# A change to a kernel

A Trainium2 kernel in Tile for eight cores. Each change is traced through the code before it is run; then its result is given, and at the end why.

## The inputs

From the reference program:

~~~python
kernel_name = 'mk_decoder_preln_d1_seqx_r4_fae1e5'
~~~

The reference program's inputs, by name, type and shape, before any split over the cores:

~~~text
x: bfloat16 [2, 1024, 256]
ctx_768: bfloat16 [2, 154, 192]
L0_attn_Wq: bfloat16 [256, 256]
L0_attn_bq: bfloat16 [256]
L0_attn_Wk: bfloat16 [256, 256]
L0_attn_bk: bfloat16 [256]
L0_attn_Wv: bfloat16 [256, 256]
L0_attn_bv: bfloat16 [256]
L0_attn_Wo: bfloat16 [256, 256]
L0_attn_bo: bfloat16 [256]
L0_xattn_w_q: bfloat16 [256, 1024]
L0_xattn_w_k: bfloat16 [192, 1024]
L0_xattn_w_v: bfloat16 [192, 1024]
L0_xattn_w_o: bfloat16 [1024, 256]
L0_xattn_b_o: bfloat16 [256]
L0_ffn_w_router: bfloat16 [16, 256]
L0_ffn_gate_up_proj: bfloat16 [16, 256, 1024]
L0_ffn_down_proj: bfloat16 [16, 512, 256]
L0_ffn_w_gate: bfloat16 [512, 256]
L0_ffn_w_up: bfloat16 [512, 256]
L0_ffn_w_down: bfloat16 [256, 512]
~~~

## The kernel

This version passes the check below.

~~~python
import concourse.bass as bass
import concourse.tile as tile
from concourse import mybir
from concourse.libnrt import PhysicalAddress, logical_to_physical_core_id
from concourse.kernels.custom_comms.operand import get_peer_info
ACT = mybir.ActivationFunctionType
ALU = mybir.AluOpType
AX = mybir.AxisListType
F32, F16, BF = mybir.dt.float32, mybir.dt.float16, mybir.dt.bfloat16
C = 64
def input_shard_spec():
    return {"x": ("core_a", None, None), "ctx_768": ("core_a", None, None)}
def kernel(tc, ins, outs):
    nc = tc.nc
    from contextlib import ExitStack
    with ExitStack() as es:
        body(nc, tc, ins, outs[0], es)
def body(nc, tc, ins, out, es):
    V, S, G, T, SP = nc.vector, nc.scalar, nc.gpsimd, nc.tensor, nc.sync
    cst = es.enter_context(tc.sbuf_pool(name="cst", bufs=1))
    wk = es.enter_context(tc.sbuf_pool(name="wk", bufs=2))
    ps = es.enter_context(tc.psum_pool(name="ps", bufs=2))
    front_cm = tc.sbuf_pool(name="front", bufs=1)
    front = front_cm.__enter__()
    NE_ = 8
    n_ = [0]
    def sb(shape, dt, name):
        return cst.tile(shape, dt, name=name)
    def fr(shape, dt, name):
        return front.tile(shape, dt, name=name)
    def tmp(shape, dt, tag, bufs=2):
        n_[0] += 1
        return wk.tile(shape, dt, name=f"{tag}_{n_[0]}", tag=tag, bufs=bufs)
    def ftmp(shape, dt, tag, bufs=2):
        n_[0] += 1
        return front.tile(shape, dt, name=f"{tag}_{n_[0]}", tag=tag, bufs=bufs)
    def psS(shape=(128, 1024), dt=F32):
        n_[0] += 1
        return ps.tile(list(shape), dt, name=f"S{n_[0]}", tag="S", bufs=2)
    def psM(shape=(128, 512), dt=F32):
        n_[0] += 1
        return ps.tile(list(shape), dt, name=f"M{n_[0]}", tag="M", bufs=2)
    def psA(shape=(128, 512), dt=F32):
        n_[0] += 1
        return ps.tile(list(shape), dt, name=f"A{n_[0]}", tag="A", bufs=2)
    x = ins["x"][0]
    x_all = fr([128, 8, 256], BF, "x_all")
    xq = fr([128, 2, 256], BF, "xq")
    xqv = x.rearrange("(t p j) d -> j p t d", p=128, j=4)
    def load_x(i, n):
        SP.dma_start(out=x_all[:, i:i + n, :], in_=x[128 * i:128 * (i + n)].rearrange("(t p) d -> p t d", p=128))
    def loadw(name, rows, cols, nm, al=None):
        k = rows // 128
        w = (al or sb)([128, k, cols], BF, nm)
        SP.dma_start(out=w[:], in_=ins[name].rearrange("(k p) n -> p k n", p=128))
        return w
    jv = S.partition_id() % 4
    load_x(0, 1)
    S.dma_start(out=xq[:, 0, :], in_=xqv[bass.ds(jv, 1), :, 0, :].rearrange("a p d -> (a p) d"))
    load_x(1, 2)
    Wq_ = loadw("L0_attn_Wq", 256, 256, "Wq_", fr)
    S.dma_start(out=xq[:, 1, :], in_=xqv[bass.ds(jv, 1), :, 1, :].rearrange("a p d -> (a p) d"))
    bq = fr([128, 2], BF, "bq")
    SP.dma_start(out=bq[:], in_=ins["L0_attn_bq"].rearrange("(t p) -> p t", p=128), allow_slow_non_contiguous=True)
    Wk_ = loadw("L0_attn_Wk", 256, 256, "Wk_", fr)
    Wv_ = loadw("L0_attn_Wv", 256, 256, "Wv_", fr)
    load_x(3, 1)
    bv = fr([128, 2], BF, "bv")
    SP.dma_start(out=bv[:], in_=ins["L0_attn_bv"].rearrange("(t p) -> p t", p=128), allow_slow_non_contiguous=True)
    ctx = ins["ctx_768"][0]
    cx0 = fr([128, 192], BF, "cx0")
    cx1 = fr([128, 192], BF, "cx1")
    SP.dma_start(out=cx0[:], in_=ctx[0:128, :])
    SP.dma_start(out=cx1[0:26, :], in_=ctx[128:154, :])
    wk2 = fr([128, 2, 1024], BF, "wk2")
    wv2 = fr([128, 2, 1024], BF, "wv2")
    def load_w2(w, nm):
        SP.dma_start(out=w[:, 0, :], in_=ins[nm][0:128, :])
        SP.dma_start(out=w[0:64, 1, :], in_=ins[nm][128:192, :])
    load_x(4, 2)
    load_x(6, 2)
    load_w2(wk2, "L0_xattn_w_k")
    load_w2(wv2, "L0_xattn_w_v")
    def ones_select(shape, dt, name, sels):
        t = sb(shape, dt, name)
        G.memset(t[:], 1.0)
        for pat, base, cm, op in sels:
            G.affine_select(out=t[:], in_=t[:], pattern=pat, compare_op=op, fill=0.0, base=base, channel_multiplier=cm)
        return t
    idh = ones_select([128, 128], F16, "idh", [([[1, 128]], 0, -1, ALU.is_equal)])
    mhalf = sb([128, 2], F32, "mhalf")
    G.memset(mhalf[:], -0.5)
    epst = sb([128, 1], F32, "epst")
    V.memset(epst[:], 1e-5)
    S.preload_act_table_set("natural_log_exp_and_others")
    wz = fr([128, 512], BF, "wz")
    V.memset(wz[:], 0.0)
    zs = psS([128, 512])
    for _ in range(12):
        T.matmul(zs[:], lhsT=wz[:, 0:128], rhs=wz[:], start=True, stop=True)
    idb = ones_select([128, 128], BF, "idb", [([[1, 128]], 0, -1, ALU.is_equal)])
    hm = ones_select([128, 8, 32], F16, "hm", [([[-16, 8], [0, 32]], 0, 1, ALU.is_ge),
                                               ([[16, 8], [0, 32]], 15, -1, ALU.is_ge)])
    wide = sb([128, 33, 4], BF, "wide")
    G.memset(wide[:], 1.0)
    G.affine_select(out=wide[:], in_=wide[:], pattern=[[4, 33], [1, 4]], compare_op=ALU.is_ge, fill=0.0,
                    base=0, channel_multiplier=-1)
    for w in (wk2, wv2):
        G.memset(w[64:128, 1, :], 0.0)
    def ln_stats(xt, mv, dep=None):
        st = tmp([128, 6], F32, "st")
        i = V.bn_stats(out=st[:], in_=xt)
        if dep is not None:
            after(i, dep)
        V.bn_aggr(out=mv, in_=st[:])
        return i
    def rstd_of(var, n, tag, act=False, dep=None):
        r = tmp([128, n], F32, tag + "r", 4)
        if act:
            l = tmp([128, n], F32, tag + "l", 4)
            i = S.activation(l[:], var, ACT.Ln, bias=epst[:])
            if dep is not None:
                after(i, dep)
            S.activation(r[:], l[:], ACT.Exp, scale=-0.5)
            return r
        v = tmp([128, n], F32, tag + "v", 4)
        V.tensor_scalar(out=v[:], in0=var, scalar1=1e-5, scalar2=None, op0=ALU.add)
        G.tensor_tensor(out=r[:], in0=v[:], in1=mhalf[:, 0:n], op=ALU.pow)
        return r
    KZ = sb([128, 8, 2, 128], F16, "KZ")
    KRf = sb([128, 1280], F16, "KRf")
    KR = KRf[:, 0:1024].rearrange("p (g a n) -> p g a n", g=4, a=2)
    V2 = sb([128, 16, 65], F16, "V2")
    VR = sb([128, 4, 4, 65], F16, "VR")
    def prep_ctx():
        cT = fr([128, 2, 154], BF, "cT")
        G.memset(cT[64:128, 1, :], 0.0)
        pt = psM([128, 2, 256], BF)
        T.transpose(pt[:, 0, 0:128], cx0[:, 0:128], idb[:])
        T.transpose(pt[0:64, 1, 0:128], cx0[:, 128:192], idb[:])
        T.transpose(pt[:, 0, 128:154], cx1[0:26, 0:128], idb[0:26, 0:26])
        T.transpose(pt[0:64, 1, 128:154], cx1[0:26, 128:192], idb[0:26, 0:26])
        V.tensor_copy(cT[:, 0, :], pt[:, 0, 0:154])
        V.tensor_copy(cT[0:64, 1, :], pt[0:64, 1, 0:154])
        cT4 = fr([128, 2, 4, 32], BF, "cT4")
        G.memset(cT4[:], 0.0)
        for i in range(4):
            G.tensor_copy(cT4[:, :, i, 0:26], cT[:, :, 128:154])
        yield
        G.memset(KZ[:], 0.0)
        G.memset(KRf[:], 0.0)
        for g in range(4):
            pk = psM([128, 2, 256])
            for mm in range(2):
                m = 2 * g + mm
                for k in range(2):
                    T.matmul(pk[:, mm, 0:154], lhsT=wk2[:, k, 128 * m:128 * m + 128], rhs=cT[:, k, :], start=k == 0, stop=k == 1)
            ks = ftmp([128, 2, 154], F16, "ks")
            S.copy(ks[:], pk[:, :, 0:154])
            for e in range(2):
                rows = slice(64 * e, 64 * e + 64)
                G.tensor_copy(KZ[rows, 2 * g:2 * g + 2, e, :], ks[rows, :, 0:128])
                b = 256 * g + 32 * e
                G.tensor_copy(KRf[rows, b:b + 384].rearrange("p (a n) -> p a n", a=2)[:, :, 0:26], ks[rows, :, 128:154])
            yield
        G.memset(VR[:], 0.0)
        G.memset(V2[:, :, 64:65], 1.0)
        for i in range(4):
            G.memset(VR[32 * i:32 * i + 26, :, i, 64:65], 1.0)
        for c in range(2):
            cs = slice(512 * c, 512 * c + 512)
            pv1 = psM([128, 512])
            for k in range(2):
                T.matmul(pv1[:], lhsT=cT[:, k, 0:128], rhs=wv2[:, k, cs], start=k == 0, stop=k == 1)
            S.copy(V2[:, 8 * c:8 * c + 8, 0:64], pv1[:].rearrange("p (h d) -> p h d", d=64))
            yield
            pv2 = psM([128, 512])
            for k in range(2):
                T.matmul(pv2[:], lhsT=cT4[:, k].rearrange("p a b -> p (a b)"), rhs=wv2[:, k, cs], start=k == 0, stop=k == 1)
            for i in range(4):
                rows = slice(32 * i, 32 * i + 32)
                (S.copy if c else V.tensor_copy)(VR[rows, 2 * c:2 * c + 2, i, 0:64],
                              pv2[rows, :].rearrange("p (g i d) -> p g i d", g=2, i=4)[:, :, i, :])
            yield
    xnT = fr([128, 2, 1024], F16, "xnT")
    xqT = fr([128, 2, 256], F16, "xqT")
    KT = fr([128, 2, 1024], F16, "KT")
    QB = fr([128, 2, 8, 256], F16, "QB")
    Va = fr([128, 8, 16, 17], F16, "Va")
    bqf = sb([128, 2], F32, "bqf")
    def after(inst, dep):
        tc.add_manual_dep(inst.ins, dep.ins.name, mybir.DependencyInfo(
            mybir.DependencyClass.NoSync, mybir.DependencyReason.DATA), reason="order")
    def xt_of(i):
        return x_all[:, i, :] if i < 8 else xq[:, i - 8, :]
    def front_stats(grp, dep=None, adep=None):
        m = tmp([128, 2, 2], F32, "mv", 5)
        for a, i in enumerate(grp):
            ln_stats(xt_of(i), m[:, a, :], dep)
        return m, rstd_of(m[:, :, 1], 2, "ln1", True, adep)
    def front_xT(i, a, mr, psf, cp):
        m, r = mr
        xn = ftmp([128, 256], F16, "xn", 4)
        V.tensor_scalar(out=xn[:], in0=xt_of(i), scalar1=m[:, a, 0:1], scalar2=r[:, a:a + 1],
                        op0=ALU.subtract, op1=ALU.mult)
        pt = psf([128, 2, 128], F16)
        for k in range(2):
            T.transpose(pt[:, k, :], xn[:, 128 * k:128 * k + 128], idh[:])
        return cp(xnT[:, :, 128 * i:128 * i + 128] if i < 8 else xqT[:, :, 128 * (i - 8):128 * (i - 7)], pt[:])
    def kproj(i, n, psf, cp=V.tensor_copy):
        pk = psf([128, 2, 128 * n])
        for t in range(2):
            for k in range(2):
                T.matmul(pk[:, t, :], lhsT=Wk_[:, k, 128 * t:128 * t + 128], rhs=xnT[:, k, 128 * i:128 * (i + n)],
                         start=k == 0, stop=k == 1)
        cp(KT[:, :, 128 * i:128 * (i + n)], pk[:])
    def qproj(qt, psf):
        pq = psf([128, 2, 128])
        qT = ftmp([128, 2, 128], F16, "qT")
        for t in range(2):
            for k in range(2):
                T.matmul(pq[:, t, :], lhsT=Wq_[:, k, 128 * t:128 * t + 128], rhs=xqT[:, k, 128 * qt:128 * qt + 128],
                         start=k == 0, stop=k == 1)
            ai = S.activation(qT[:, t, :], pq[:, t, :], ACT.Identity, bias=bqf[:, t:t + 1])
        for t in range(2):
            vi = V.tensor_tensor(out=QB[:, t, :, 128 * qt:128 * qt + 128].rearrange("p i (a b) -> p i a b", b=32),
                            in0=qT[:, t, :].rearrange("p (a b) -> p a b", b=32).unsqueeze(1).to_broadcast([128, 8, 4, 32]),
                            in1=hm[:].unsqueeze(2).to_broadcast([128, 8, 4, 32]), op=ALU.mult)
        return ai, vi
    def vproj(i, psf):
        pv_ = psf([128, 256])
        for k in range(2):
            T.matmul(pv_[:], lhsT=xnT[:, k, 128 * i:128 * i + 128], rhs=Wv_[:, k, :], start=k == 0, stop=k == 1)
        (S.copy if i >= 4 else V.tensor_copy)(Va[:, i, :, 0:16], pv_[:].rearrange("p (h d) -> p h d", h=16))
    m0 = front_stats((0, 8))
    m1 = front_stats((1, 2))
    V.tensor_copy(bqf[:], bq[:])
    front_xT(8, 1, m0, psM, S.copy)
    front_xT(0, 0, m0, psA, S.copy)
    qa, qv = qproj(0, psM)
    kproj(0, 1, psA, S.copy)
    front_xT(1, 0, m1, psA, V.tensor_copy)
    front_xT(2, 1, m1, psA, V.tensor_copy)
    m2 = front_stats((3, 9), qv, qa)
    cmask = sb([128, 32], BF, "cmask")
    after(S.copy(cmask[:], wide[:, 0:32, bass.ds(jv, 1)].rearrange("p a b -> p (a b)")), qa)
    G.memset(Va[:, :, :, 16:17], 1.0)
    def front_rest():
        kproj(1, 1, psM, S.copy)
        vproj(0, psM)
        yield
        kproj(2, 1, psM)
        front_xT(9, 1, m2, psM, V.tensor_copy)
        front_xT(3, 0, m2, psM, V.tensor_copy)
        yield
        vproj(1, psM)
        yield
        kproj(3, 1, psM)
        qproj(1, psM)
        yield
        vproj(2, psM)
        m3 = front_stats((4, 5), qv, qa)
        yield
        vproj(3, psM)
        m4 = front_stats((6, 7), qv, qa)
        yield
        front_xT(4, 0, m3, psM, V.tensor_copy)
        front_xT(5, 1, m3, psM, V.tensor_copy)
        yield
        kproj(4, 2, psM)
        front_xT(6, 0, m4, psM, V.tensor_copy)
        front_xT(7, 1, m4, psM, V.tensor_copy)
        yield
        kproj(6, 2, psM)
        yield
        for i in range(4, 8):
            vproj(i, psM)
            yield
    brow = sb([128, 2, 256], BF, "brow")
    G.memset(brow[:], 0.0)
    SP.dma_start(out=brow[0:1, 0, :], in_=ins["L0_attn_bo"].rearrange("(a n) -> a n", a=1))
    SP.dma_start(out=brow[0:1, 1, :], in_=ins["L0_xattn_b_o"].rearrange("(a n) -> a n", a=1))
    Wo_ = loadw("L0_attn_Wo", 256, 256, "Wo_")
    wq2 = loadw("L0_xattn_w_q", 256, 1024, "wq2")
    wo2 = loadw("L0_xattn_w_o", 1024, 256, "wo2")
    wrn = fr([16, 256], BF, "wrn")
    SP.dma_start(out=wrn[:], in_=ins["L0_ffn_w_router"][:, :])
    wgn = loadw("L0_ffn_w_gate", 512, 256, "wgn")
    wun = loadw("L0_ffn_w_up", 512, 256, "wun")
    wdn = loadw("L0_ffn_w_down", 256, 512, "wdn")
    egu, edn = {}, {}
    def load_expert(e, al):
        egu[e] = al([128, 2, 1024], BF, f"egu{e}")
        edn[e] = al([128, 4, 256], BF, f"edn{e}")
        SP.dma_start(out=egu[e][:], in_=ins["L0_ffn_gate_up_proj"][e].rearrange("(k p) n -> p k n", p=128))
        SP.dma_start(out=edn[e][:], in_=ins["L0_ffn_down_proj"][e].rearrange("(k p) n -> p k n", p=128))
    gath = sb([128, 2, 2, 4, 256], BF, "gath")
    for e in range(NE_):
        load_expert(e, sb)
    Pz = {}
    for o in (32, 64, 96):
        for r in range(2):
            Pz[o, r] = fr([128, 8, 128], BF, f"Pz{o}_{r}")
            G.memset(Pz[o, r][:, :, 0:o], 0.0)
    E0 = sb([128, 128], BF, "E0")
    G.memset(E0[:], 0.0)
    G.memset(E0[0:1, :], 1.0)
    def late_consts():
        U = ones_select([128, 128], BF, "U", [([[1, 128]], -1, -1, ALU.is_ge)])
        on128 = sb([128, 128], BF, "on128")
        G.memset(on128[:], 1.0)
        iota_s = sb([128, 1024], F16, "iota_s")
        G.iota(iota_s[:], [[1, 1024]], base=0, channel_multiplier=0, allow_small_or_imprecise_dtypes=True)
        pidx = sb([128, 8], F32, "pidx")
        G.iota(pidx[:], [[128, 8]], base=0, channel_multiplier=1, allow_small_or_imprecise_dtypes=True)
        return U, on128, iota_s, pidx
    def prep_res():
        bvb = fr([128, 2, 128], BF, "bvb")
        ib = V.tensor_copy(bvb[:], bv[:].unsqueeze(2).to_broadcast([128, 2, 128]))
        after(ib, qv)
        pb = psM([128, 256])
        for t in range(2):
            T.matmul(pb[:], lhsT=bvb[:, t, :], rhs=Wo_[:, t, :], start=t == 0, stop=False)
        T.matmul(pb[:], lhsT=E0[:], rhs=brow[:, 0, :], start=False, stop=True)
        xr = sb([128, 2, 256], F32, "xr")
        for t in range(2):
            V.tensor_add(xr[:, t, :], xq[:, t, :], pb[:])
        return xr
    def prep_ffn():
        def tr(dst, srcs):
            pt = psA([128, len(srcs), 128], BF)
            for a, s in enumerate(srcs):
                after(T.transpose(pt[:, a, :], s, idb[:]), lastS[-1])
            S.copy(dst, pt[:])
        wgT = sb([128, 2, 512], BF, "wgT")
        wuT = sb([128, 2, 512], BF, "wuT")
        for wT, wn in ((wgT, wgn), (wuT, wun)):
            for k in range(2):
                tr(wT[:, k, :].rearrange("p (a b) -> p a b", a=4), [wn[:, a, 128 * k:128 * k + 128] for a in range(4)])
        wdT = sb([128, 4, 256], BF, "wdT")
        for k in range(2):
            tr(wdT[:, :, 128 * k:128 * k + 128], [wdn[:, k, 128 * a:128 * a + 128] for a in range(4)])
        return wgT, wuT, wdT
    def prep_router():
        wrT = sb([128, 2, 16], BF, "wrT")
        pt = psA([128, 2, 16], BF)
        for k in range(2):
            T.transpose(pt[:, k, :], wrn[:, 128 * k:128 * k + 128], idb[0:16, 0:16])
        S.copy(wrT[:], pt[:])
        return wrT
    pvps = [psA([128, 16, 17]) for _ in range(2)]
    x1 = sb([128, 2, 256], F32, "x1")
    rls = sb([128, 4, 16, 1], F32, "rls")
    nz = {32: 0, 64: 0, 96: 0}
    lastS, lastA, mark = [], [], {}
    def scores(qt, kb, t):
        d = kb - 4 * qt
        o = max(0, 32 * d)
        s_ = psS([128, 8, 128])
        for a in range(0, 8, 4):
            mi = T.matmul(s_[:, a:a + 4, o:], lhsT=KT[:, t, 128 * kb:128 * kb + 128],
                     rhs=QB[:, t, a:a + 4, 128 * qt + o:128 * qt + 128], start=True, stop=True)
        lastS.append(mi)
        if o:
            P = Pz[o, nz[o] % 2]
            nz[o] += 1
        else:
            P = ftmp([128, 8, 128], BF, "P0", 3)
        S.activation(P[:, :, o:], s_[:, :, o:], ACT.Exp, scale=0.25)
        if d >= 0:
            V.tensor_tensor(out=P[:, :, o:o + 32], in0=P[:, :, o:o + 32],
                            in1=cmask[:].unsqueeze(1).to_broadcast([128, 8, 32]), op=ALU.mult)
        return P
    def pv(qt, kb, t, P):
        for h in range(8):
            T.matmul(pvps[qt][:, 8 * t + h, :], lhsT=P[:, h, :], rhs=Va[:, kb, 8 * t + h, :],
                     start=kb == 0 and t == 0 and h == 0, stop=kb == 4 * qt + 3 and t == 1 and h == 7, skip_group_check=True)
    def attention(units):
        prev = None
        for u in units:
            P = scores(*u)
            yield
            if prev:
                pv(*prev)
            prev = (*u, P)
        pv(*prev)
    def attn_out(qt):
        rl = rls[:, qt]
        V.reciprocal(rl, pvps[qt][:, :, 16:17])
        y = tmp([128, 16, 16], F16, "y")
        V.tensor_mul(y[:], pvps[qt][:, :, 0:16], rl.to_broadcast([128, 16, 16]))
        yf = y[:].rearrange("p h d -> p (h d)")
        yield
        pt = psM([128, 2, 128], F16)
        for k in range(2):
            T.transpose(pt[:, k, :], yf[:, 128 * k:128 * k + 128], idh[:])
        yT = tmp([128, 2, 128], F16, "yT")
        V.tensor_copy(yT[:], pt[:])
        yield
        po = psM([128, 256])
        for k in range(2):
            T.matmul(po[:], lhsT=yT[:, k, :], rhs=Wo_[:, k, :], start=k == 0, stop=k == 1)
        V.tensor_add(x1[:, qt, :], xr[:, qt, :], po[:])
        yield
    x2 = sb([128, 2, 256], F32, "x2")
    def norm_T(src, tag, act=False):
        m_ = tmp([128, 2], F32, "mvq")
        mark["bn"] = ln_stats(src, m_[:])
        r = rstd_of(m_[:, 1:2], 1, "lnq", act)
        xn = tmp([128, 256], F16, tag)
        mark["xn"] = V.tensor_scalar(out=xn[:], in0=src, scalar1=m_[:, 0:1], scalar2=r[:], op0=ALU.subtract, op1=ALU.mult)
        yield
        pt = psM([128, 2, 128], F16)
        for k in range(2):
            i = T.transpose(pt[:, k, :], xn[:, 128 * k:128 * k + 128], idh[:])
            if k == 0:
                mark["Tr"] = i
        return xn, pt
    def cross(qt, alt):
        _, pt = yield from norm_T(x1[:, qt, :], "xn1", True)
        xT = tmp([128, 2, 128], F16, "xT")
        V.tensor_copy(xT[:], pt[:])
        yield
        q2 = tmp([128, 8, 128], F16, "q2")
        P2 = tmp([128, 16, 128], BF, "P2")
        PR = tmp([128, 4, 128], BF, "PR")
        for a in range(4):
            pq = psM([128, 2, 128])
            for m in range(2):
                for k in range(2):
                    mark["q2", qt] = T.matmul(pq[:, m, :], lhsT=wq2[:, k, 128 * (2 * a + m):128 * (2 * a + m) + 128], rhs=xT[:, k, :],
                             start=k == 0, stop=k == 1)
            (V.tensor_copy if a % 2 else alt)(q2[:, 2 * a:2 * a + 2, :], pq[:])
            if a % 2:
                yield
        for half in range(2):
            s_ = psS([128, 8, 128])
            for a in range(8):
                h = 8 * half + a
                mark["S", qt] = T.matmul(s_[:, a, :], lhsT=KZ[:, h // 2, h % 2, :], rhs=q2[:, h // 2, :], start=True, stop=True)
                if a % 4 == 3:
                    ai = S.activation(P2[:, h - 3:h + 1, :], s_[:, a - 3:a + 1, :], ACT.Exp, scale=0.125)
            if half == 0:
                sr = psM([128, 4, 128])
                for g in range(4):
                    for mm in range(2):
                        T.matmul(sr[:, g, :], lhsT=KR[:, g, mm, :], rhs=q2[:, 2 * g + mm, :], start=mm == 0, stop=mm == 1)
                S.activation(PR[:], sr[:], ACT.Exp, scale=0.125)
            yield
        if qt:
            lastA.append(ai)
        y = tmp([128, 16, 64], F16, "y2", 2)
        yf = y[:].rearrange("p h d -> p (h d)")
        yT = tmp([128, 8, 128], F16, "y2T", 2)
        rl = rls[:, 2 + qt]
        for half in range(2):
            o_ = psS([128, 2, 512])
            ov = [o_[:, b, 0:260].rearrange("p (i d) -> p i d", d=65) for b in range(2)]
            for b in range(2):
                g = 2 * half + b
                for i in range(4):
                    T.matmul(ov[b][:, i, :], lhsT=P2[:, 4 * g + i, :], rhs=V2[:, 4 * g + i, :], start=i == 0, stop=False,
                             skip_group_check=True)
                mark["pv", qt, g] = T.matmul(o_[:, b, 0:260], lhsT=PR[:, g, :], rhs=VR[:, g].rearrange("p i d -> p (i d)"),
                         start=False, stop=True, skip_group_check=True)
                hs = slice(4 * g, 4 * g + 4)
                V.reciprocal(rl[:, hs, :], ov[b][:, :, 64:65])
                mark["y", qt] = V.tensor_mul(y[:, hs, :], ov[b][:, :, 0:64], rl[:, hs, :].to_broadcast([128, 4, 64]))
            yield
            pt = psM([128, 4, 128], F16)
            for b in range(2):
                for m in range(2 * b, 2 * b + 2):
                    mm = 4 * half + m
                    mark["T", qt] = T.transpose(pt[:, m, :], yf[:, 128 * mm:128 * mm + 128], idh[:])
                mark["yT", qt] = alt(yT[:, 4 * half + 2 * b:4 * half + 2 * b + 2, :], pt[:, 2 * b:2 * b + 2, :])
            yield
        po = psM([128, 256])
        for m in range(8):
            i = T.matmul(po[:], lhsT=yT[:, m, :], rhs=wo2[:, m, :], start=m == 0, stop=False)
            mark["po", qt, m] = i
        mark["po", qt] = T.matmul(po[:], lhsT=E0[:], rhs=brow[:, 1, :], start=False, stop=True)
        V.tensor_add(x2[:, qt, :], x1[:, qt, :], po[:])
        yield
    xn2 = [None, None]
    x2T = sb([128, 2, 2, 128], F16, "x2T")
    oh = sb([128, 2, 16], BF, "oh")
    idx = sb([128, 2], F32, "idx")
    sc = sb([128, 2], F32, "sc")
    def route(qt):
        xn, pt = yield from norm_T(x2[:, qt, :], f"xn2{qt}")
        xn2[qt] = xn
        mark["x2T"] = V.tensor_copy(x2T[:, :, qt, :], pt[:])
        lg = psM([128, 16])
        for k in range(2):
            i = T.matmul(lg[:], lhsT=x2T[:, k, qt, :], rhs=wrT[:, k, :], start=k == 0, stop=k == 1)
            if k == 0:
                mark["lg"] = i
        m8 = tmp([128, 8], F32, "m8")
        V.max(out=m8[:], in_=lg[:])
        i8 = tmp([128, 8], mybir.dt.uint32, "i8")
        V.max_index(out=i8[:], in_max=m8[:], in_values=lg[:])
        V.tensor_copy(idx[:, qt:qt + 1], i8[:, 0:1])
        V.tensor_scalar(out=oh[:, qt, :], in0=iota_s[:, 0:16], scalar1=idx[:, qt:qt + 1], scalar2=None, op0=ALU.is_equal)
        th = tmp([128, 1], F32, "th")
        if qt:
            S.activation(th[:], m8[:, 0:1], ACT.Tanh, scale=0.5)
            V.tensor_scalar(out=sc[:, 1:2], in0=th[:], scalar1=0.5, scalar2=0.5, op0=ALU.mult, op1=ALU.add)
        else:
            mark["th"] = S.activation(th[:], m8[:, 0:1], ACT.Exp, scale=-1.0)
            th1 = tmp([128, 1], F32, "th1")
            V.tensor_scalar(out=th1[:], in0=th[:], scalar1=1.0, scalar2=None, op0=ALU.add)
            V.reciprocal(sc[:, 0:1], th1[:])
        yield
    def ltm(shape, dt, tag, bufs=2):
        n_[0] += 1
        return late.tile(shape, dt, name=f"{tag}_{n_[0]}", tag=tag, bufs=bufs)
    slot = sb([128, 2], F32, "slot")
    pos = sb([128, 2], F32, "pos")
    D, px, dl = [], [], []
    def dispatch(qt):
        pp = psM([128, 16])
        T.matmul(pp[:], lhsT=U[:], rhs=oh[:, qt, :], start=True, stop=qt == 0)
        if qt:
            T.matmul(pp[:], lhsT=on128[:], rhs=oh[:, 0, :], start=False, stop=True)
        jk = tmp([128, 16], F32, "jk")
        V.scalar_tensor_tensor(out=jk[:], in0=pp[:], scalar=1.0, in1=oh[:, qt, :], op0=ALU.mult, op1=ALU.mult,
                               accum_out=pos[:, qt:qt + 1])
        V.scalar_tensor_tensor(out=slot[:, qt:qt + 1], in0=idx[:, qt:qt + 1], scalar=float(C), in1=pos[:, qt:qt + 1],
                               op0=ALU.mult, op1=ALU.add)
        d = ltm([128, 1024], F16, "D")
        for c in range(2):
            mark["D", qt, c] = V.tensor_scalar(out=d[:, 512 * c:512 * c + 512], in0=iota_s[:, 512 * c:512 * c + 512], scalar1=slot[:, qt:qt + 1],
                            scalar2=sc[:, qt:qt + 1], op0=ALU.is_equal, op1=ALU.mult)
        D.append(d)
        yield
        for c in range(2):
            if qt == 0:
                px.append(psS([128, 2, 512]))
            for k in range(2):
                mark["px", qt, c, k] = lastX = T.matmul(px[c][:, k, :], lhsT=xn2[qt][:, 128 * k:128 * k + 128], rhs=d[:, 512 * c:512 * c + 512],
                         start=qt == 0, stop=qt == 1)
            if qt:
                for k in range(2):
                    i = (V.tensor_copy if c else S.copy)(Xd[:, k, 512 * c:512 * c + 512], px[c][:, k, :])
                if c == 0:
                    lastA.append(i)
        dl.append(lastX)
        yield
    def slots_T():
        sbc = psM([128, 256])
        for qt in range(2):
            sl = tmp([128, 128], F16, "sl")
            V.tensor_scalar(out=sl[:], in0=on128[:], scalar1=slot[:, qt:qt + 1], scalar2=None, op0=ALU.mult)
            mi = T.matmul(sbc[:, 128 * qt:128 * qt + 128], lhsT=sl[:], rhs=idh[:], start=True, stop=True)
            after(mi, dl[1])
        sbs = tmp([128, 256], F16, "sbs")
        V.tensor_copy(sbs[:], sbc[:])
        return sbs
    oacc, hTs = [None, None], [None, None]
    def shared(qt, alloc, behind=None, psf=psM):
        hT = alloc([128, 4, 128], BF, "hT")
        for fp in range(2):
            pgu = psf([128, 2, 2, 128])
            for f2 in range(2):
                f = 2 * fp + f2
                for a, w in enumerate((wgT, wuT)):
                    for k in range(2):
                        mi = T.matmul(pgu[:, f2, a, :], lhsT=w[:, k, 128 * f:128 * f + 128], rhs=x2T[:, k, qt, :],
                                      start=k == 0, stop=k == 1)
                        if behind is not None:
                            after(mi, behind)
            sg = alloc([128, 2, 128], BF, "sg")
            ai = S.activation(sg[:], pgu[:, :, 0, :], ACT.Silu)
            if behind is not None:
                after(ai, lastA[-1])
            mark["hT", qt, fp] = V.tensor_mul(hT[:, 2 * fp:2 * fp + 2, :], sg[:], pgu[:, :, 1, :])
            yield
        hTs[qt] = hT
    def shared_down(qt, last, behind=None):
        oacc[qt] = psA([128, 256])
        for f in range(4):
            mi = T.matmul(oacc[qt][:], lhsT=hTs[qt][:, f, :], rhs=wdT[:, f, :], start=f == 0, stop=last and f == 3,
                          skip_group_check=True)
            if behind is not None:
                after(mi, behind)
    def guard():
        o = tmp([128, 64], BF, "ok1")
        rf = rls[:].rearrange("p a h o -> p (a h o)")
        G.tensor_scalar(out=o[:], in0=rf, scalar1=1e25, scalar2=None, op0=ALU.is_le)
        o2 = tmp([128, 64], BF, "ok2")
        G.tensor_scalar(out=o2[:], in0=rf, scalar1=1e-25, scalar2=None, op0=ALU.is_ge)
        okm = tmp([128, 66], BF, "okm")
        G.tensor_tensor(out=okm[:, 0:64], in0=o[:], in1=o2[:], op=ALU.mult)
        G.tensor_scalar(out=okm[:, 64:66], in0=pos[:], scalar1=C - 0.5, scalar2=None, op0=ALU.is_lt)
        pg = psM([128, 66])
        T.matmul(pg[0:1, :], lhsT=on128[:, 0:1], rhs=okm[:], start=True, stop=True)
        tot = tmp([1, 1], F32, "tot")
        V.tensor_reduce(out=tot[:], in_=pg[0:1, :], axis=AX.X, op=ALU.add)
        flag = tmp([1, 1], mybir.dt.int32, "flag")
        V.tensor_scalar(out=flag[:], in0=tot[:], scalar1=66 * 128 - 0.5, scalar2=None, op0=ALU.is_lt)
        return flag
    def experts(sbs, first):
        last = [first]
        gus, hss, yss, dts = {}, {}, {}, {}
        def pe(i, head):
            if head:
                after(i, last[0])
            last[0] = i
        def gate_up(pr):
            gu = psS([128, 2, 8, C])
            hs = ltm([128, 2, 4, C], BF, "hs", 4)
            for a in range(2):
                e = 2 * pr + a
                for m in range(8):
                    for k in range(2):
                        pe(T.matmul(gu[:, a, m, :], lhsT=egu[e][:, k, 128 * m:128 * m + 128], rhs=Xd[:, k, C * e:C * e + C],
                                    start=k == 0, stop=k == 1), (a, m, k) == (0, 0, 0))
            sg = ltm([128, 2, 4, C], BF, "sge")
            S.activation(sg[:], gu[:, :, 0:4, :], ACT.Silu)
            V.tensor_mul(hs[:], sg[:], gu[:, :, 4:8, :])
            DT = ltm([128, 256], F16, "DT", 4)
            V.tensor_scalar(out=DT[:], in0=sbs[:], scalar1=pidx[:, pr:pr + 1], scalar2=None, op0=ALU.is_equal)
            hss[pr], dts[pr] = hs, DT
        def down(pr):
            hs = hss[pr]
            py = psM([128, 256])
            for f in range(4):
                for a in range(2):
                    pe(T.matmul(py[64 * a:64 * a + 64, :], lhsT=hs[:, a, f, :], rhs=edn[2 * pr + a][:, f, :],
                                start=f == 0, stop=f == 3), (f, a) == (0, 0))
            ys = ltm([128, 256], BF, "ys", 4)
            S.copy(ys[:], py[:])
            yss[pr] = ys
        def combine(pr, qts=(0, 1)):
            for qt in qts:
                pe(T.matmul(oacc[qt][:], lhsT=dts[pr][:, 128 * qt:128 * qt + 128], rhs=yss[pr][:], start=False, stop=pr == 7,
                            skip_group_check=True), qt == qts[0])
        for k in range(5):
            if k < 4:
                gate_up(2 * k)
            if k:
                down(2 * k - 2)
                if k == 4:
                    combine(4)
                    combine(5)
                down(2 * k - 1)
            if k < 4:
                gate_up(2 * k + 1)
            if k and k < 3:
                combine(2 * k - 2)
                combine(2 * k - 1)
            if k == 1:
                flag = guard()
        combine(6)
        combine(7)
        return flag
    def slow(ob):
        with tc.sbuf_pool(name="slow", bufs=1) as sp:
            def st(shape, dt, tag, bufs=1):
                n_[0] += 1
                return sp.tile(shape, dt, name=f"{tag}_{n_[0]}", tag=tag, bufs=bufs)
            def drain(g):
                try:
                    while True:
                        next(g)
                except StopIteration as e:
                    return e.value
            def trs(dst, srcs, idn=None):
                pt = psM([128, len(srcs), 128], srcs[0].dtype)
                for a, s in enumerate(srcs):
                    T.transpose(pt[:, a, :], s, idh[:] if srcs[0].dtype == F16 else idb[:])
                V.tensor_copy(dst, pt[:])
            xa = st([128, 8, 256], BF, "xa")
            SP.dma_start(out=xa[:], in_=x.rearrange("(t p) d -> p t d", p=128))
            w = {}
            for nm in ("Wq", "Wk", "Wv"):
                w[nm] = st([128, 2, 256], BF, nm)
                SP.dma_start(out=w[nm][:], in_=ins["L0_attn_" + nm].rearrange("(k p) n -> p k n", p=128))
            xT = st([128, 2, 1024], F16, "xT")
            for i in range(8):
                m_ = st([128, 2], F32, "m_", 2)
                ln_stats(xa[:, i, :], m_[:])
                r = rstd_of(m_[:, 1:2], 1, "lns")
                xn = st([128, 256], F16, "xn", 2)
                V.tensor_scalar(out=xn[:], in0=xa[:, i, :], scalar1=m_[:, 0:1], scalar2=r[:], op0=ALU.subtract, op1=ALU.mult)
                trs(xT[:, :, 128 * i:128 * i + 128], [xn[:, 0:128], xn[:, 128:256]])
            qx = st([128, 2, 256], F16, "qx")
            for k in range(2):
                S.copy(qx[:, k, :], xT[:, k, :].rearrange("p (i j) -> p i j", j=4)[:, :, bass.ds(jv, 1)].rearrange("p a b -> p (a b)"))
            kT = st([128, 2, 1024], F16, "kT")
            vs = st([128, 8, 256], F16, "vs")
            qT = st([128, 2, 256], F16, "qT")
            for t in range(2):
                for c in range(2):
                    pk = psM([128, 512])
                    for k in range(2):
                        T.matmul(pk[:], lhsT=w["Wk"][:, k, 128 * t:128 * t + 128], rhs=xT[:, k, 512 * c:512 * c + 512],
                                 start=k == 0, stop=k == 1)
                    V.tensor_copy(kT[:, t, 512 * c:512 * c + 512], pk[:])
                pq = psM([128, 256])
                for k in range(2):
                    T.matmul(pq[:], lhsT=w["Wq"][:, k, 128 * t:128 * t + 128], rhs=qx[:, k, :], start=k == 0, stop=k == 1)
                S.activation(qT[:, t, :], pq[:], ACT.Identity, bias=bqf[:, t:t + 1])
            for i in range(8):
                pv_ = psM([128, 256])
                for k in range(2):
                    T.matmul(pv_[:], lhsT=xT[:, k, 128 * i:128 * i + 128], rhs=w["Wv"][:, k, :], start=k == 0, stop=k == 1)
                V.tensor_copy(vs[:, i, :], pv_[:])
            qj = st([128, 4], F32, "qj")
            G.iota(qj[:], [[1, 4]], base=0, channel_multiplier=4, allow_small_or_imprecise_dtypes=True)
            qp = st([128, 2], F32, "qp")
            S.copy(qp[:, 0:1], qj[:, bass.ds(jv, 1)])
            V.tensor_scalar(out=qp[:, 1:2], in0=qp[:, 0:1], scalar1=512.0, scalar2=None, op0=ALU.add)
            def softmax(parts, scale):
                n = len(parts)
                mx = st([128, n], F32, "mx", 2)
                for a, (s, _) in enumerate(parts):
                    V.tensor_reduce(out=mx[:, a:a + 1], in_=s, axis=AX.X, op=ALU.max)
                m1 = st([128, 1], F32, "m1", 2)
                V.tensor_reduce(out=m1[:], in_=mx[:], axis=AX.X, op=ALU.max)
                nm = st([128, 1], F32, "nm", 2)
                V.tensor_scalar(out=nm[:], in0=m1[:], scalar1=-scale, scalar2=None, op0=ALU.mult)
                l = st([128, n], F32, "l", 2)
                for a, (s, d) in enumerate(parts):
                    S.activation(d, s, ACT.Exp, scale=scale, bias=nm[:], accum_out=l[:, a:a + 1])
                l1 = st([128, 1], F32, "l1", 2)
                V.tensor_reduce(out=l1[:], in_=l[:], axis=AX.X, op=ALU.add)
                rl = st([128, 1], F32, "rl", 2)
                V.reciprocal(rl[:], l1[:])
                return rl
            for qt in range(2):
                nk = 512 * (qt + 1)
                ms = st([128, 1024], F32, "ms")
                V.tensor_scalar(out=ms[:], in0=iota_s[:], scalar1=qp[:, qt:qt + 1], scalar2=-1e30, op0=ALU.is_gt, op1=ALU.mult)
                y = st([128, 256], F16, "y")
                for h in range(16):
                    t, i = h // 8, h % 8
                    qz = st([128, 128], F16, "qz", 2)
                    V.tensor_mul(qz[:], qT[:, t, 128 * qt:128 * qt + 128], hm[:, i, 0:1].to_broadcast([128, 128]))
                    s_ = psS([128, 1024])
                    for c in range(qt + 1):
                        T.matmul(s_[:, 512 * c:512 * c + 512], lhsT=qz[:], rhs=kT[:, t, 512 * c:512 * c + 512], start=True, stop=True)
                    sm = st([128, 1024], F32, "sm")
                    V.tensor_add(sm[:, 0:nk], s_[:, 0:nk], ms[:, 0:nk])
                    P = st([128, 1024], F16, "P")
                    rl = softmax([(sm[:, 0:nk], P[:, 0:nk])], 0.25)
                    PT = st([128, 8, 128], F16, "PT")
                    trs(PT[:, 0:nk // 128, :], [P[:, 128 * b:128 * b + 128] for b in range(nk // 128)])
                    o_ = psM([128, 16])
                    for b in range(nk // 128):
                        T.matmul(o_[:], lhsT=PT[:, b, :], rhs=vs[:, b, 16 * h:16 * h + 16], start=b == 0, stop=b == nk // 128 - 1)
                    V.tensor_scalar(out=y[:, 16 * h:16 * h + 16], in0=o_[:], scalar1=rl[:], scalar2=None, op0=ALU.mult)
                yT = st([128, 2, 128], F16, "yT")
                trs(yT[:], [y[:, 0:128], y[:, 128:256]])
                po = psM([128, 256])
                for k in range(2):
                    T.matmul(po[:], lhsT=yT[:, k, :], rhs=Wo_[:, k, :], start=k == 0, stop=k == 1)
                V.tensor_add(x1[:, qt, :], xr[:, qt, :], po[:])
            for qt in range(2):
                xn = drain(norm_T(x1[:, qt, :], "xn1"))[0]
                xc = st([128, 2, 128], F16, "xc")
                trs(xc[:], [xn[:, 0:128], xn[:, 128:256]])
                y = st([128, 16, 64], F16, "yc")
                for m in range(8):
                    pq = psM([128, 128])
                    for k in range(2):
                        T.matmul(pq[:], lhsT=wq2[:, k, 128 * m:128 * m + 128], rhs=xc[:, k, :], start=k == 0, stop=k == 1)
                    q2 = st([128, 128], F16, "q2", 2)
                    V.tensor_copy(q2[:], pq[:])
                    for e in range(2):
                        h = 2 * m + e
                        g, i = h // 4, h % 4
                        s_ = psS([128, 256])
                        T.matmul(s_[:, 0:128], lhsT=q2[:], rhs=KZ[:, m, e, :], start=True, stop=True)
                        T.matmul(s_[:, 128:154], lhsT=q2[:], rhs=KR[:, g, m % 2, 32 * i:32 * i + 26], start=True, stop=True)
                        P = st([128, 256], F16, "Pc", 2)
                        V.memset(P[:], 0.0)
                        rl = softmax([(s_[:, 0:128], P[:, 0:128]), (s_[:, 128:154], P[:, 128 + 32 * i:154 + 32 * i])], 0.125)
                        PT = st([128, 2, 128], F16, "PTc")
                        trs(PT[:], [P[:, 0:128], P[:, 128:256]])
                        o_ = psM([128, 64])
                        T.matmul(o_[:], lhsT=PT[:, 0, :], rhs=V2[:, h, 0:64], start=True, stop=False)
                        T.matmul(o_[:], lhsT=PT[:, 1, :], rhs=VR[:, g, i, 0:64], start=False, stop=True)
                        V.tensor_scalar(out=y[:, h, :], in0=o_[:], scalar1=rl[:], scalar2=None, op0=ALU.mult)
                yf = y[:].rearrange("p h d -> p (h d)")
                yT = st([128, 8, 128], F16, "yTc")
                trs(yT[:], [yf[:, 128 * m:128 * m + 128] for m in range(8)])
                po = psM([128, 256])
                for m in range(8):
                    T.matmul(po[:], lhsT=yT[:, m, :], rhs=wo2[:, m, :], start=m == 0, stop=False)
                T.matmul(po[:], lhsT=E0[:], rhs=brow[:, 1, :], start=False, stop=True)
                V.tensor_add(x2[:, qt, :], x1[:, qt, :], po[:])
            for qt in range(2):
                drain(route(qt))
            ohf = st([128, 2, 16], F32, "ohf")
            V.tensor_copy(ohf[:], oh[:])
            xsT = st([128, 2, 256], F16, "xsT")
            for qt in range(2):
                xs = st([128, 256], F16, "xs")
                V.tensor_scalar(out=xs[:], in0=xn2[qt][:], scalar1=sc[:, qt:qt + 1], scalar2=None, op0=ALU.mult)
                trs(xsT[:, :, 128 * qt:128 * qt + 128], [xs[:, 0:128], xs[:, 128:256]])
            for qt in range(2):
                drain(shared(qt, st))
                shared_down(qt, True)
            acc = st([128, 2, 256], F32, "acc")
            for qt in range(2):
                V.tensor_add(acc[:, qt, :], x2[:, qt, :], oacc[qt][:])
            for e in range(16):
                wgu = st([128, 2, 1024], BF, "wgu", 2)
                wdn_ = st([128, 4, 256], BF, "wdn_", 2)
                SP.dma_start(out=wgu[:], in_=ins["L0_ffn_gate_up_proj"][e].rearrange("(k p) n -> p k n", p=128))
                SP.dma_start(out=wdn_[:], in_=ins["L0_ffn_down_proj"][e].rearrange("(k p) n -> p k n", p=128))
                hT = st([128, 4, 256], BF, "hTe", 2)
                for f in range(4):
                    pgu = psM([128, 2, 256])
                    for a in range(2):
                        for k in range(2):
                            T.matmul(pgu[:, a, :], lhsT=wgu[:, k, 512 * a + 128 * f:512 * a + 128 * f + 128], rhs=xsT[:, k, :],
                                     start=k == 0, stop=k == 1)
                    sg = st([128, 256], BF, "sge", 2)
                    S.activation(sg[:], pgu[:, 0, :], ACT.Silu)
                    V.tensor_mul(hT[:, f, :], sg[:], pgu[:, 1, :])
                for qt in range(2):
                    py = psA([128, 256])
                    for f in range(4):
                        T.matmul(py[:], lhsT=hT[:, f, 128 * qt:128 * qt + 128], rhs=wdn_[:, f, :], start=f == 0, stop=f == 3)
                    V.scalar_tensor_tensor(out=acc[:, qt, :], in0=py[:], scalar=ohf[:, qt, e:e + 1], in1=acc[:, qt, :],
                                           op0=ALU.mult, op1=ALU.add)
            V.tensor_copy(ob[:], acc[:])
    def chain(*gens):
        for g in gens:
            yield from g
    def run(main, fill=()):
        fill = iter(fill)
        for _ in main:
            next(fill, None)
        for _ in fill:
            pass
    def steps(g, n):
        while True:
            for i in range(n):
                if next(g, g) is g:
                    return
            yield
    rest = front_rest()
    run(attention([(0, kb, t) for kb in range(4) for t in range(2)]), steps(rest, 2))
    xr = prep_res()
    U, on128, iota_s, pidx = late_consts()
    wrT = prep_router()
    c0 = chain(attn_out(0), cross(0, V.tensor_copy))
    att = attention([(1, kb, t) for kb in range(8) for t in range(2)])
    pc = prep_ctx()
    for n, _ in enumerate(att):
        next(pc, None)
        if n < 7:
            next(c0, None)
    front_cm.__exit__(None, None, None)
    late_cm = tc.sbuf_pool(name="late", bufs=1, reuse_waits="tile")
    late = late_cm.__enter__()
    def lt(shape, dt, name):
        return late.tile(shape, dt, name=name)
    for e in range(NE_, 16):
        load_expert(e, lt)
    Xd = lt([128, 2, 1024], F16, "Xd")
    c1 = chain(attn_out(1), cross(1, S.copy))
    d0 = dispatch(0)
    c0 = chain(c0, route(0), d0)
    for g in "101010101010111011111000":
        next(c0 if g == "0" else c1, None)
    for g in (c1, c0):
        for _ in g:
            pass
    lastA.append(S.preload_act_table_set("silu_and_others"))
    after(lastA[-1], mark["yT", 1])
    after(lastA[-1], mark["th"])
    for m in range(9):
        after(mark["po", 0, m] if m < 8 else mark["po", 0], mark["pv", 1, m // 3])
    for i, j in (("bn", ("y", 1)), ("Tr", ("T", 1)), ("lg", ("po", 1)), ("th", ("yT", 1))):
        after(mark[i], mark[j])
    wgT, wuT, wdT = prep_ffn()
    run(shared(0, ltm, mark["po", 1], psA))
    run(route(1))
    run(dispatch(1))
    after(mark["D", 0, 0], mark["xn"])
    after(mark["D", 0, 1], mark["x2T"])
    for k in range(2):
        after(mark["px", 0, 0, k], mark["Tr"])
        after(mark["px", 0, 1, k], mark["lg"])
        after(mark["hT", 0, k], mark["D", 1, 1])
    shared_down(0, False, dl[1])
    run(shared(1, ltm, dl[1]))
    shared_down(1, False, dl[1])
    sbs = slots_T()
    flag = experts(sbs, dl[1])
    ob = sb([128, 2, 256], BF, "ob")
    for qt in range(2):
        V.tensor_add(ob[:, qt, :], x2[:, qt, :], oacc[qt][:])
    late_cm.__exit__(None, None, None)
    bad = nc.values_load(flag[:], min_val=0, max_val=1)
    with tc.If(bad > 0, preferred_fallthrough_block=False):
        slow(ob)
    gather(nc, tc, ob, out, gath)
def gather(nc, tc, ob, out, gath):
    SP = nc.sync
    ov = out.rearrange("b (t p j) d -> b t p j d", p=128, j=4)
    NE = 8
    with tc.collective(replica_groups=[list(range(8))], shared_outs=[gath[:]], sems=4) as cc:
        for arm in tc.SwitchCoreId([mybir.EngineType.Pool], n=128):
            r = arm.logical % 8
            dst = PhysicalAddress.from_phys(
                logical_to_physical_core_id(arm.logical - r, arm.node_id_4), node_id=arm.node_id_4)
            peer = get_peer_info(arm.pa, dst)
            mask, n = 0, 0
            for i in range(16):
                if peer.peer_dma_mask >> i & 1 and n < NE:
                    mask |= 1 << i
                    n += 1
            assert n == NE, n
            for t in range(2):
                cc.remote_dma(gath[:, t, r // 4, r % 4, :], ob[:, t, :], remote_sem=cc.sems[2 * t + r // 4], pid=dst.pnc, routing_id=dst.rid,
                              dma_engine_mask=mask)
            if r == 0:
                for t in range(2):
                    for b in range(2):
                        cc.wait_inc(cc.sems[2 * t + b], 4 * NE, acquire=[gath[:, t, b]])
    pid = SP.partition_id()
    with tc.If(pid == 0):
        for t in range(2):
            for b in range(2):
                SP.dma_start(out=ov[b, t], in_=gath[:, t, b])
~~~

## The check

Each version is built for the chip and then run in the instruction-level simulator with its race detector on. The run must end, and the outputs must be finite and agree with the reference within bounds. A version can fail by a data race, a semaphore race, a deadlock, NaN or inf, wrong values, a read of memory that it has not written, or a refusal by the build. The simulator fills memory that was never written with NaN and refuses most reads of bytes that still belong to an earlier tile. Tile gives a tile its slot at its first write; tiles of one tag take their slots in the order in which the code first writes them, while other ready work may be reordered; a deadlock over slots is found when the kernel is built.

## Change 1, to the kernel above

~~~diff
--- before.py
+++ after.py
@@ -489,12 +489,14 @@
     def route(qt):
         xn, pt = yield from norm_T(x2[:, qt, :], f"xn2{qt}")
         xn2[qt] = xn
-        mark["x2T"] = V.tensor_copy(x2T[:, :, qt, :], pt[:])
+        mark["x2T", qt] = V.tensor_copy(x2T[:, :, qt, :], pt[:])
         lg = psM([128, 16])
         for k in range(2):
             i = T.matmul(lg[:], lhsT=x2T[:, k, qt, :], rhs=wrT[:, k, :], start=k == 0, stop=k == 1)
             if k == 0:
                 mark["lg"] = i
+        if qt:
+            warm(4)
         m8 = tmp([128, 8], F32, "m8")
         V.max(out=m8[:], in_=lg[:])
         i8 = tmp([128, 8], mybir.dt.uint32, "i8")
@@ -511,6 +513,10 @@
             V.tensor_scalar(out=th1[:], in0=th[:], scalar1=1.0, scalar2=None, op0=ALU.add)
             V.reciprocal(sc[:, 0:1], th1[:])
         yield
+    def warm(n):
+        z = psM([128, 128])
+        for _ in range(n):
+            T.matmul(z[:], lhsT=idb[:], rhs=idb[:], start=True, stop=True)
     def ltm(shape, dt, tag, bufs=2):
         n_[0] += 1
         return late.tile(shape, dt, name=f"{tag}_{n_[0]}", tag=tag, bufs=bufs)
@@ -522,6 +528,8 @@
         T.matmul(pp[:], lhsT=U[:], rhs=oh[:, qt, :], start=True, stop=qt == 0)
         if qt:
             T.matmul(pp[:], lhsT=on128[:], rhs=oh[:, 0, :], start=False, stop=True)
+        if qt:
+            warm(10)
         jk = tmp([128, 16], F32, "jk")
         V.scalar_tensor_tensor(out=jk[:], in0=pp[:], scalar=1.0, in1=oh[:, qt, :], op0=ALU.mult, op1=ALU.mult,
                                accum_out=pos[:, qt:qt + 1])
@@ -576,8 +584,8 @@
             mark["hT", qt, fp] = V.tensor_mul(hT[:, 2 * fp:2 * fp + 2, :], sg[:], pgu[:, :, 1, :])
             yield
         hTs[qt] = hT
-    def shared_down(qt, last, behind=None):
-        oacc[qt] = psA([128, 256])
+    def shared_down(qt, last, behind=None, psf=psA):
+        oacc[qt] = psf([128, 256])
         for f in range(4):
             mi = T.matmul(oacc[qt][:], lhsT=hTs[qt][:, f, :], rhs=wdT[:, f, :], start=f == 0, stop=last and f == 3,
                           skip_group_check=True)
@@ -654,7 +662,7 @@
         combine(6)
         combine(7)
         return flag
-    def slow(ob):
+    def slow(total):
         with tc.sbuf_pool(name="slow", bufs=1) as sp:
             def st(shape, dt, tag, bufs=1):
                 n_[0] += 1
@@ -801,7 +809,7 @@
                 trs(xsT[:, :, 128 * qt:128 * qt + 128], [xs[:, 0:128], xs[:, 128:256]])
             for qt in range(2):
                 drain(shared(qt, st))
-                shared_down(qt, True)
+                shared_down(qt, True, None, psS)
             acc = st([128, 2, 256], F32, "acc")
             for qt in range(2):
                 V.tensor_add(acc[:, qt, :], x2[:, qt, :], oacc[qt][:])
@@ -821,12 +829,14 @@
                     S.activation(sg[:], pgu[:, 0, :], ACT.Silu)
                     V.tensor_mul(hT[:, f, :], sg[:], pgu[:, 1, :])
                 for qt in range(2):
-                    py = psA([128, 256])
+                    py = psS([128, 256])
                     for f in range(4):
                         T.matmul(py[:], lhsT=hT[:, f, 128 * qt:128 * qt + 128], rhs=wdn_[:, f, :], start=f == 0, stop=f == 3)
                     V.scalar_tensor_tensor(out=acc[:, qt, :], in0=py[:], scalar=ohf[:, qt, e:e + 1], in1=acc[:, qt, :],
                                            op0=ALU.mult, op1=ALU.add)
-            V.tensor_copy(ob[:], acc[:])
+            for qt in range(2):
+                V.tensor_copy(total[qt][:], acc[:, qt, :])
+            G.memset(x2[:], 0.0)
     def chain(*gens):
         for g in gens:
             yield from g
@@ -881,8 +891,9 @@
     run(shared(0, ltm, mark["po", 1], psA))
     run(route(1))
     run(dispatch(1))
+    after(mark["x2T", 0], mark["bn"])
     after(mark["D", 0, 0], mark["xn"])
-    after(mark["D", 0, 1], mark["x2T"])
+    after(mark["D", 0, 1], mark["x2T", 1])
     for k in range(2):
         after(mark["px", 0, 0, k], mark["Tr"])
         after(mark["px", 0, 1, k], mark["lg"])
@@ -892,13 +903,14 @@
     shared_down(1, False, dl[1])
     sbs = slots_T()
     flag = experts(sbs, dl[1])
-    ob = sb([128, 2, 256], BF, "ob")
-    for qt in range(2):
-        V.tensor_add(ob[:, qt, :], x2[:, qt, :], oacc[qt][:])
     late_cm.__exit__(None, None, None)
+    total = list(oacc)
     bad = nc.values_load(flag[:], min_val=0, max_val=1)
     with tc.If(bad > 0, preferred_fallthrough_block=False):
-        slow(ob)
+        slow(total)
+    ob = [sb([128, 256], BF, f"ob{qt}") for qt in range(2)]
+    for qt in range(2):
+        V.tensor_add(ob[qt][:], x2[:, qt, :], total[qt][:])
     gather(nc, tc, ob, out, gath)
 def gather(nc, tc, ob, out, gath):
     SP = nc.sync
@@ -917,7 +929,7 @@
                     n += 1
             assert n == NE, n
             for t in range(2):
-                cc.remote_dma(gath[:, t, r // 4, r % 4, :], ob[:, t, :], remote_sem=cc.sems[2 * t + r // 4], pid=dst.pnc, routing_id=dst.rid,
+                cc.remote_dma(gath[:, t, r // 4, r % 4, :], ob[t][:], remote_sem=cc.sems[2 * t + r // 4], pid=dst.pnc, routing_id=dst.rid,
                               dma_engine_mask=mask)
             if r == 0:
                 for t in range(2):
~~~

### Trace

1. The hunks in order.
 - `route`: the mark becomes `mark["x2T", qt]`, and `warm(4)` follows `lg` when qt is 1. Touches PSUM tag M.
 - `warm`: takes one `psM([128, 128])` tile and issues n matmuls `idb` × `idb`.
 - `dispatch(1)`: `warm(10)` after `pp`.
 - `shared_down`: a `psf` argument, default `psA`.
 - `slow`: takes `total`. Its `shared_down` and `py` move from tag A to tag S. Its end writes `total[qt]` in PSUM and zeroes `x2`.
 - Main flow: new edge `after(mark["x2T", 0], mark["bn"])`; the D edge is renamed to `mark["x2T", 1]`.
 - Tail: `ob` becomes two [128, 256] BF tiles, first written after the `If`.
 - `gather`: the source is `ob[t][:]`.

2. PSUM room. S has 2 slots of [128, 1024] F32, 4 KiB each, so 4 banks. M has 2 banks and A has 2 banks, 8 in all. `z` is 512 bytes in an M slot, so no bank is added. All 8 stay in use, and only slot order matters.

3. `warm(4)` in `route(1)`. Are there enough M slots? The M order from `route(0)` on is pt0, lg0, pp0, pt1, lg1, z, pp1, z2, then two `pgu` of `shared(1)`, then `sbc`. When z is first written, pt1 and lg1 hold the slots. pt1's only reader is the copy `mark["x2T", 1]`, which stands earlier and needs neither z nor anything after it. z takes pt1's slot. pp1 needs z or lg1 back: z has no reader and is free after its four matmuls. z2 needs lg1, whose readers are `V.max` and `V.max_index`, or pp1, whose reader is `jk`. `oh[:, 1]`, needed by pp1, comes from lg1's readers. None of these waits on z2. No cycle.

4. Operands of `warm`. `idb` is BF [128, 128] in `cst`, written by `ones_select` long before, and `cst` stays open. Both operands are bf16 and the output is fp32, 128 columns within one bank. Every matmul has `start=True, stop=True`, so the first-matmul flag clears bits only in z's own bank. pp1's group has already seen its stop, and its bank is another one. The T neighbours are lg1 before and pp1 after, each on its own tile; the Trainium skill (PSUM) keeps different banks free of collision. `warm` is defined later in `body` than `route`, but before any generator body runs. Closed.

5. The new edge: the `route(0)` copy into `x2T[:, :, 0, :]` waits for `mark["bn"]`. Which `bn`? It is set in `norm_T`, and the line runs after `run(route(1))`, so it is the `bn_stats` on `x2[:, 1, :]`. The target is an instruction traced later, so a cycle has to be ruled out. bn1 needs x2[1], hence po(1) and all of `cross(1)`. pt0 stays in an M slot until bn1, and lg0 cannot be written before the copy. If any M tile of `cross(1)` came after lg0 in code order, the build would deadlock.

6. Interleaving by hand. c0 had 7 steps in the second attention loop: three of `attn_out(0)`, `norm_T`, xT, and two of q2. Left in `cross(0)`: 2 score steps, 4 pv/transpose steps, 1 po step, so 7. c1 has 3 + 1 + 1 + 2 + 2 + 4 + 1 = 14 steps. The string `101010101010111011111000` has 24 characters, with ones 6 + 3 + 5 = 14 and zeros 6 + 1 + 3 = 10. The seventh zero, at position 16, traces po(0). The fourteenth one, at position 21, traces po(1) and `V.tensor_add(x2[:, 1, :], ...)`. Only the last three zeros reach `route(0)`: norm, rest, and the first step of `dispatch(0)`. So every M tile of `cross(1)` precedes pt0, and po(1) is released by its add with no wait on the copy.

7. Other ways for bn1 to need the copy.
 - The `st` tag has 2 slots: bn1's tile takes the one of `cross(1)`, read by its `bn_aggr` long before. `mvq` is written by `bn_aggr`, not by bn1.
 - Manual edges reaching back from bn1: po(0,m) waits on pv(1,·), bn0 waits on y(1), Tr0 on T(1), lg0 on po(1), th0 on yT(1). All point from chain 0 to chain 1. `cross(1)` has no edge to the `route(0)` copy.
 - The Silu preload waits on th0, which waits on lg0 and the copy, hence now on bn1. `route(1)` uses `act=False`, so its norm goes through G `pow`, and bn1 itself uses only V. The exps of `cross(1)` do not wait on the preload.
 - S tiles: all scores and `o_` of `cross(1)` precede `px`.
 The graph stays acyclic.

8. The renamed edge. The old `mark["x2T"]` held route(1)'s copy when read; `mark["x2T", 1]` is the same instruction. No other read of the old key is printed. px(0,0,k) waits on Tr1, which needs pt1's slot. pt0, lg0 and pp0 are released by copy, max and `jk`, none of which needs `px`. Closed.

9. A slots across the `If`. `oacc[0]` and `oacc[1]` take both A slots and are now read after the `If`. Would anything in `slow` ask for A? `norm_T`, `trs`, `route`, `warm` and `shared` (default `psf=psM`) use M or S. `shared_down(qt, True, None, psS)` and `py = psS(...)` were the remaining A users and are moved. `prep_ffn` and `prep_router` are not called there. No third A tile exists.

10. S slots in `slow`. The last score tile is released by `softmax`'s reads. The two `oacc` tiles take both S slots, with no S request between them; the `acc` adds read them. Then `py` rotates 32 times, each read at once by `scalar_tensor_tensor`. `psS([128, 256])` occupies one bank of the slot, so each accumulation group sits in one bank.

11. Does `slow` lose the original accumulators? It rebinds `oacc[qt]` at trace time, but `total = list(oacc)` is taken before the call. `total[qt]` still names the A tiles, which the final add reads on either branch.

12. Values. Branch not taken: `ob[qt] = x2[:, qt] + total[qt]`, the old sum. Taken: acc starts from `x2` plus shared, `total` receives acc, x2 becomes 0, and the add gives acc. `G.memset(x2[:], 0.0)` is SBUF only, traced after `acc` reads x2, and Tile orders that write after the reads. `V.tensor_copy` into PSUM is fp32, which the Trainium skill (PSUM) requires to be a 4-byte dtype. The final add has one PSUM and one SBUF input, legal on VectorE. `acc` and `total` are both F32, so no extra rounding.

13. Ordering of `total`. The last TensorE writes are `combine(7)`, the V write lies in the `If`, and the V read lies after it. Tile's history covers the tiles on both paths. The matmuls have all been traced before the `If`.

14. `ob` tiles. Names ob0 and ob1 differ, 512 bytes each, 1,024 in all as before. Both are fully written before `gather`. `ob[t][:]` is [128, 256] against `gath[:, t, r // 4, r % 4, :]`, also [128, 256]. Counts `4 * NE` and sems are untouched. The late pool closes earlier relative to the add, but the add reads no late tile.

15. Weighing. No fault was found. The riskiest change is the edge from the `route(0)` copy to bn1, which would close a slot cycle if any `cross(1)` M tile followed lg0; the string with its fourteen ones before the last three zeros closes it. Next is the read of `total` past the `If`, closed by `py = psS([128, 256])` and the snapshot. The forecast is a pass, with residual risk in how the builder carries PSUM tiles across the conditional.

Verdict before the run: it passes the check (chance of passing: 88 in 100).

### Result

The version passed the check.

## Why change 1 passed

A near version deadlocked:

~~~text
concourse.bass_interp.DeadlockException: Deadlock detected!
Tile wdn__1256_4549 (needed by I-4551, InstDMACopy from kernel.py::820) is waiting for a slot of tag 'wdn_' of pool 'slow' (bufs=2); all of that tag's slots are held by wdn__1230_4451, wdn__1243_4500.
Tile A1240_4487 (needed by I-4488, InstMatmult from kernel.py::834) is waiting for a slot of tag 'A' of pool 'ps' (bufs=2); all of that tag's slots are held by A1221_4412, A1227_4442.
Tile hTe_1257_4552 (needed by I-4560, InstTensorTensor from kernel.py::830) is waiting for a slot of tag 'hTe' of pool 'slow' (bufs=2); all of that tag's slots are held by hTe_1231_4454, hTe_1244_4503.
[cut]
~~~

From that version to this one (the hunks that bear on the fault; 3 others are left out):

~~~diff
--- before.py
+++ after.py
@@ -585,6 +585,6 @@
             yield
         hTs[qt] = hT
-    def shared_down(qt, last, behind=None):
-        oacc[qt] = psA([128, 256])
+    def shared_down(qt, last, behind=None, psf=psA):
+        oacc[qt] = psf([128, 256])
         for f in range(4):
             mi = T.matmul(oacc[qt][:], lhsT=hTs[qt][:, f, :], rhs=wdT[:, f, :], start=f == 0, stop=last and f == 3,
@@ -663,5 +663,5 @@
         combine(7)
         return flag
-    def slow():
+    def slow(total):
         with tc.sbuf_pool(name="slow", bufs=1) as sp:
             def st(shape, dt, tag, bufs=1):
@@ -810,5 +810,5 @@
             for qt in range(2):
                 drain(shared(qt, st))
-                shared_down(qt, True)
+                shared_down(qt, True, None, psS)
             acc = st([128, 2, 256], F32, "acc")
             for qt in range(2):
@@ -830,5 +830,5 @@
                     V.tensor_mul(hT[:, f, :], sg[:], pgu[:, 1, :])
                 for qt in range(2):
-                    py = psA([128, 256])
+                    py = psS([128, 256])
                     for f in range(4):
                         T.matmul(py[:], lhsT=hT[:, f, 128 * qt:128 * qt + 128], rhs=wdn_[:, f, :], start=f == 0, stop=f == 3)
@@ -836,5 +836,5 @@
                                            op0=ALU.mult, op1=ALU.add)
             for qt in range(2):
-                V.tensor_copy(oacc[qt][:], acc[:, qt, :])
+                V.tensor_copy(total[qt][:], acc[:, qt, :])
             G.memset(x2[:], 0.0)
     def chain(*gens):
@@ -905,10 +905,11 @@
     flag = experts(sbs, dl[1])
     late_cm.__exit__(None, None, None)
+    total = list(oacc)
     bad = nc.values_load(flag[:], min_val=0, max_val=1)
     with tc.If(bad > 0, preferred_fallthrough_block=False):
-        slow()
+        slow(total)
     ob = [sb([128, 256], BF, f"ob{qt}") for qt in range(2)]
     for qt in range(2):
-        V.tensor_add(ob[qt][:], x2[:, qt, :], oacc[qt][:])
+        V.tensor_add(ob[qt][:], x2[:, qt, :], total[qt][:])
     gather(nc, tc, ob, out, gath)
 def gather(nc, tc, ob, out, gath):
~~~

The place most likely to break is the pair of A slots around the `If`. `total = list(oacc)` keeps both accumulators live until `V.tensor_add(ob[qt][:], x2[:, qt, :], total[qt][:])` after it, so a third A request inside `slow` could never be served. `shared_down(qt, True, None, psS)` and `py = psS([128, 256])` keep `slow` off tag A.

The near version shows the cost. Its `slow` rebound `oacc` through `psA`, giving A1221 and A1227. Counting `n_` onward, A1240 is the first `py`. It waits for one of those two. They stay held for `V.tensor_copy(oacc[qt][:], acc[:, qt, :])`, whose `acc` needs every `py`, and for the add after the branch. The stuck `wdn_` and `hTe` tiles follow from that: experts behind an unserved `py` release neither.

The earlier passing kernel also had `py = psA`. There `ob` was added before the `If` and `slow` ended in `V.tensor_copy(ob[:], acc[:])`, so no A tile had a reader past the add that consumed it: the `ob` add for the main accumulators, the `acc` update for those inside `slow`.

The deciding rule, a tag's slot is freed only after its tile's last access, is what the message shows.

On a chip. No chip run of this version is shown, and a pass in the simulator leaves that open.

The trace in hindsight. Steps 9 and 11 decided it: both A slots live past the `If`, the two remaining A users moved to S, and the snapshot taken before `slow` rebinds `oacc`. The recounts hold: 14 ones and 10 zeros in the string, seventh zero at position 16, 7 steps left in `cross(0)`, 32 `py` tiles. Step 15 ranks the `bn` edge above the A slots; the near version broke at the A slots. Step 13 rests on how Tile carries tile history across the conditional, which no printed line states. The pass settles that no slot cycle exists and that the edge builds. Whether the check ever took the `slow` branch is not shown, so the values of that branch rest on the reasoning in step 12 and not on a run shown here.

To carry over. When a PSUM tile's last read is moved past a conditional, count the tag's slots and, if the live tiles hold them all, check that no code inside the branch still requests that tag, and that a name rebound inside the branch is captured before it.
